# A change to a kernel

A Trainium2 kernel in Tile for eight cores. Each change is traced through the code before it is run; then its result is given, and at the end why.

## The inputs

From the reference program:

~~~python
kernel_name = 'mk_sandwich_d1_jaxref_r2_5a92f1'
~~~

The reference program's inputs, by name, type and shape, before any split over the cores:

~~~text
L0_attn_x: bfloat16 [2, 4096, 512]
L0_attn_W_qkvz: bfloat16 [512, 4096]
L0_attn_W_ba: bfloat16 [512, 16]
L0_attn_conv_w: bfloat16 [3072, 1, 4]
L0_attn_dt_bias: bfloat16 [8]
L0_attn_A_log: bfloat16 [8]
L0_attn_norm_weight: bfloat16 [128]
L0_attn_W_out: bfloat16 [1024, 512]
L0_ffn_weight: bfloat16 [512, 512]
L0_ffn_ln_gamma: bfloat16 [512]
L0_ffn_ln_beta: bfloat16 [512]
~~~

## The kernel

This version passes the check below.

~~~python
import concourse.bass as bass
import concourse.tile as tile
from concourse import mybir
BF = mybir.dt.bfloat16
F32 = mybir.dt.float32
ALU = mybir.AluOpType
ACTF = mybir.ActivationFunctionType
AX = mybir.AxisListType
PSUM = bass.MemoryType.PSUM
MESH = ("core_a", "core_b", "hbm")
GROUPS = [[0, 1, 2, 3, 4, 5, 6, 7]]
P = 128
NCH = (2, 4, 4, 4, 4, 4, 4, 4, 2)
NR = len(NCH)
HP = 300
TAIL = 1
LEVELS = (2, 4, 8, 16, 32, 64)
def input_shard_spec():
    return {
        "L0_attn_W_qkvz": (None, MESH),
        "L0_attn_W_ba": (None, MESH),
        "L0_attn_dt_bias": (MESH,),
        "L0_attn_A_log": (MESH,),
    }
def kernel(tc, ins, outs):
    nc = tc.nc
    ins = {k: v[tuple(slice(None) for _ in v.shape)] for k, v in ins.items()}
    x = ins["L0_attn_x"].flatten_outer_dims()
    out = outs[0]
    import contextlib
    with contextlib.ExitStack() as es:
        ep = lambda **k: es.enter_context(tc.tile_pool(**k))
        const = ep(name="const", bufs=1)
        big = ep(name="big", bufs=3)
        ln = ep(name="ln", bufs=2)
        un = ep(name="un", bufs=2)
        sc = ep(name="sc", bufs=2)
        po = ep(name="po", bufs=1)
        psA = ep(name="psA", bufs=2, space=PSUM)
        psC = ep(name="psC", bufs=1, space=PSUM)
        psP = ep(name="psP", bufs=1, space=PSUM)
        psI = ep(name="psI", bufs=2, space=PSUM)
        psS = ep(name="psS", bufs=1, space=PSUM)
        psO = ep(name="psO", bufs=1, space=PSUM)
        ident = const.tile([P, P], BF, name="ident")
        tri = const.tile([P, P], BF, name="tri")
        low = const.tile([P, P], BF, name="low")
        m1 = const.tile([P, P], BF, name="m1")
        ones = const.tile([P, P], BF, name="ones")
        onesf = const.tile([P, P], F32, name="onesf")
        nhalf = const.tile([P, 16], F32, name="nhalf")
        phalf = const.tile([P, 16], F32, name="phalf")
        nc.vector.memset(ones[:], 1.0)
        nc.vector.memset(onesf[:], 1.0)
        nc.vector.memset(nhalf[:], -0.5)
        nc.vector.memset(phalf[:], 0.5)
        nc.gpsimd.affine_select(ident[:], ones[:], pattern=[[1, P]], compare_op=ALU.is_equal, fill=0.0, base=0, channel_multiplier=-1)
        pid = nc.sync.partition_id()
        start = [sum(NCH[:g]) * P for g in range(NR)]
        rows = {n: pid * (32 * n) + (pid // 4) * (4096 - 128 * n) for n in sorted(set(NCH))}
        def own(g):
            return bass.ds(rows[NCH[g]] + start[g], 32 * NCH[g])
        wq = const.tile([P, 4, 512], BF, name="wq")
        nc.scalar.dma_start(out=wq[:], in_=ins["L0_attn_W_qkvz"].rearrange("(k p) n -> p k n", p=P))
        wba = const.tile([P, 4, 2], BF, name="wba")
        nc.scalar.dma_start(out=wba[:], in_=ins["L0_attn_W_ba"].rearrange("(k p) n -> p k n", p=P))
        every = {}
        def gather(g):
            w = 32 * NCH[g]
            xo = ln.tile([P, 512], BF, name="xo")[:w]
            nc.sync.dma_start(out=xo, in_=x[own(g), :])
            mv = ln.tile([P, 2], F32, name="mv")[:w]
            rs = ln.tile([P, 1], F32, name="rs")[:w]
            st = ln.tile([P, 6], F32, name="st")[:w]
            nc.vector.bn_stats(st, xo)
            nc.vector.bn_aggr(mv, st)
            nc.vector.tensor_scalar(rs, mv[:, 1:2], 1e-5, None, op0=ALU.add)
            nc.gpsimd.tensor_tensor(rs, rs, nhalf[:w, :1], op=ALU.pow)
            xn = ln.tile([P, 512], BF, name="xn")[:w]
            nc.vector.tensor_scalar(xn, xo, mv[:, 0:1], rs[:, 0:1], op0=ALU.subtract, op1=ALU.mult)
            pt = psP.tile([P, 4, w], BF, name="pt", tag="p")
            for k in range(4):
                nc.tensor.transpose(pt[:, k, :], xn[:, k * P : (k + 1) * P], ident[:w, :w])
            send = ln.tile([P, 4, w], BF, name="send")
            nc.scalar.copy(send[:], pt[:])
            ev = big.tile([P, 8, 4, w], BF, name="every")
            sv = send[:].rearrange("p k t -> p (k t)")
            evv = ev[:].rearrange("p r k t -> p r (k t)")
            with tc.collective(replica_groups=GROUPS, shared_outs=[evv], sems=1, stream=f"ag{g % 2}") as cc:
                (recv,) = cc.sems
                inc = cc.remote_dma_broadcast_einops(evv, sv, remote_sem=recv, repeat="R p f -> S p R f")
                cc.wait_inc(recv, inc, acquire=[evv])
            every[g] = ev
        def pieces(g, r):
            m, w = 4 // NCH[g], 32 * NCH[g]
            return [(every[g][:, r * m + i], slice(i * w, i * w + w)) for i in range(m)]
        gather(0)
        gather(1)
        nc.gpsimd.affine_select(tri[:], ones[:], pattern=[[1, P]], compare_op=ALU.is_ge, fill=0.0, base=0, channel_multiplier=-1)
        nc.gpsimd.affine_select(low[:], ones[:], pattern=[[-1, P]], compare_op=ALU.is_gt, fill=0.0, base=0, channel_multiplier=1)
        nc.vector.memset(m1[:], -1.0)
        maskb = const.tile([P, P], BF, name="maskb")
        nc.gpsimd.memset(maskb[:], 0.0)
        nc.gpsimd.affine_select(maskb[:], maskb[:], pattern=[[1, P]], compare_op=ALU.is_ge, fill=-1e30, base=0, channel_multiplier=-1)
        m1v = m1[:].rearrange("p (n two) -> p n two", two=2)
        nc.gpsimd.affine_select(m1v, m1v, pattern=[[2, 64], [1, 2]], compare_op=ALU.is_equal, fill=0.0, base=-1, channel_multiplier=-1)
        nc.vector.memset(m1v[:, :, 0], 0.0)
        mask = {}
        for b in LEVELS:
            mk = const.tile([P, 64], BF, name=f"mask{b}")
            nc.vector.memset(mk[:], -1.0)
            v = mk[:].rearrange("p (n b) -> p n b", b=b)
            nc.gpsimd.affine_select(v, v, pattern=[[-2 * b, 64 // b], [0, b]], compare_op=ALU.is_ge, fill=0.0, base=-b, channel_multiplier=1)
            nc.gpsimd.affine_select(v, v, pattern=[[2 * b, 64 // b], [0, b]], compare_op=ALU.is_ge, fill=0.0, base=2 * b - 1, channel_multiplier=-1)
            mask[b] = mk
        cwb = const.tile([P, 3, 4], BF, name="cwb")
        pid2 = nc.sync.partition_id()
        for s in range(3):
            nc.sync.dma_start(out=cwb[:, s, :], in_=ins["L0_attn_conv_w"][bass.ds(pid2 * P + s * 1024, P), 0, :])
        cwf = const.tile([P, 3, 4], F32, name="cwf")
        nc.vector.tensor_copy(cwf[:], cwb[:])
        diag = const.tile([P, 3, 4, P], BF, name="diag")
        for s in range(3):
            for j in range(4):
                nc.vector.tensor_scalar(diag[:, s, j, :], ident[:], cwf[:, s, j : j + 1], None, op0=ALU.mult)
        dtb = const.tile([P, 2], BF, name="dtb")
        nc.scalar.dma_start(out=dtb[:, 0:1], in_=ins["L0_attn_dt_bias"].unsqueeze(0).to_broadcast([P, 1]))
        nc.scalar.dma_start(out=dtb[:, 1:2], in_=ins["L0_attn_A_log"].unsqueeze(0).to_broadcast([P, 1]))
        dtf = const.tile([P, 2], F32, name="dtf")
        nc.vector.tensor_copy(dtf[:], dtb[:])
        nea = const.tile([P, 1], F32, name="nea")
        nc.scalar.activation(nea[:], dtf[:, 1:2], ACTF.Exp)
        nc.vector.tensor_scalar(nea[:], nea[:], -1.0, None, op0=ALU.mult)
        Yb = [const.tile([P, 8, P], BF, name=f"Y{b}") for b in LEVELS]
        for t in Yb:
            nc.vector.memset(t[:], 0.0)
        Sf = const.tile([P, 2, P], F32, name="Sf")
        nc.vector.memset(Sf[:], 0.0)
        Sb0 = sc.tile([P, 2, P], BF, name="Sb")
        nc.vector.memset(Sb0[:], 0.0)
        state = {"Sb": Sb0, "silu": None, "exp": None}
        def after(inst):
            return contextlib.nullcontext() if inst is None else tc.issue_after(inst.ins)
        def bc(ap):
            return ap.unsqueeze(2).to_broadcast([P, ap.shape[1], P])
        def bn(t, n):
            return t[:].unsqueeze(1).to_broadcast([P, n, P])
        late = {}
        def late_weights():
            wo = const.tile([P, 8, 512], BF, name="wo")
            nc.scalar.dma_start(out=wo[:], in_=ins["L0_attn_W_out"].rearrange("(h p) n -> p h n", p=P))
            nwb = const.tile([P, 1], BF, name="nwb")
            nc.scalar.dma_start(out=nwb[:], in_=ins["L0_attn_norm_weight"].unsqueeze(1))
            nwf = const.tile([P, 1], F32, name="nwf")
            nc.vector.tensor_copy(nwf[:], nwb[:])
            wos = wo
            nc.vector.tensor_scalar(wos[:], wo[:], nwf[:], None, op0=ALU.mult)
            wf = po.tile([P, 4, 512], BF, name="wf", tag="eo", bufs=2)
            nc.scalar.dma_start(out=wf[:], in_=ins["L0_ffn_weight"].rearrange("(k p) n -> p k n", p=P))
            lgb = const.tile([P, 2, 512], BF, name="lgb")
            nc.scalar.dma_start(out=lgb[:, 0, :], in_=ins["L0_ffn_ln_gamma"].unsqueeze(0).to_broadcast([P, 512]))
            nc.scalar.dma_start(out=lgb[:, 1, :], in_=ins["L0_ffn_ln_beta"].unsqueeze(0).to_broadcast([P, 512]))
            wsum = const.tile([P, 1], F32, name="wsum")
            nc.vector.tensor_reduce(wsum[:], wf[:].rearrange("p k n -> p (k n)"), axis=AX.X, op=ALU.add, apply_absolute_value=True)
            pb = psP.tile([P, 1], F32, name="pb", tag="p")
            nc.tensor.matmul(pb[:], lhsT=onesf[:], rhs=wsum[:], start=True, stop=True)
            fbeta = const.tile([P, 1], F32, name="fbeta")
            nc.vector.tensor_scalar(fbeta[:], pb[:], 1.0 / (512 * 512), None, op0=ALU.mult)
            thr = const.tile([P, 2], F32, name="thr")
            nc.vector.tensor_scalar(thr[:, 0:1], fbeta[:], 1e-5, 0.5, op0=ALU.add, op1=ALU.mult)
            nc.vector.tensor_scalar(thr[:, 1:2], fbeta[:], 1e-5, -0.5, op0=ALU.add, op1=ALU.mult)
            fb128 = const.tile([P, 1], F32, name="fb128")
            nc.vector.tensor_scalar(fb128[:], fbeta[:], 1.0 / 128.0, None, op0=ALU.mult)
            wneg = const.tile([P, 4, 512], BF, name="wneg")
            wt = wneg
            nc.vector.tensor_scalar(wneg[:], wf[:], thr[:, 1:2], None, op0=ALU.is_lt)
            nc.vector.scalar_tensor_tensor(wt[:], wf[:], thr[:, 0:1], wneg[:], op0=ALU.is_gt, op1=ALU.subtract)
            late.update(wos=wos, lgb=lgb, fb128=fb128, wt=wt)
        def scalars(g):
            n = NCH[g]
            m = 2 * n
            pba = psC.tile([P, m, 2], F32, name="pba", tag="c")
            for r in range(m):
                for e, part in pieces(g, r):
                    for k in range(4):
                        nc.tensor.matmul(pba[part, r, :], lhsT=e[:, k, :], rhs=wba[:, k, :], start=(k == 0), stop=(k == 3))
            xa = un.tile([P, m], F32, name="xa")
            nc.vector.tensor_scalar(xa[:], pba[:, :, 1], dtf[:, 0:1], None, op0=ALU.add)
            ab = un.tile([P, 2, m], F32, name="ab")
            nc.vector.scalar_tensor_tensor(ab[:, 0, :], xa[:], -1.0, xa[:], op0=ALU.mult, op1=ALU.max)
            nc.vector.tensor_copy(ab[:, 1, :], pba[:, :, 0])
            with contextlib.ExitStack() as st:
                if state["silu"] is not None:
                    st.enter_context(tc.issue_after(state["silu"].ins))
                if state["exp"] is None:
                    state["exp"] = nc.scalar.preload_act_table_set("natural_log_exp_and_others")
            with tc.issue_after(state["exp"].ins):
                nc.scalar.activation(ab[:], ab[:], ACTF.Exp, scale=-1.0)
                lnv = un.tile([P, m], F32, name="lnv")
                nc.scalar.activation(lnv[:], ab[:, 0, :], ACTF.Ln, bias=1.0)
                beta = un.tile([P, m], F32, name="beta")
                nc.vector.tensor_scalar(beta[:], ab[:, 1, :], 1.0, None, op0=ALU.add)
                nc.vector.reciprocal(beta[:], beta[:])
                nc.vector.scalar_tensor_tensor(xa[:], xa[:], 0.0, lnv[:], op0=ALU.max, op1=ALU.add)
                gb = un.tile([P, m], BF, name="gb")
                nc.vector.tensor_scalar(gb[:], xa[:], nea[:], None, op0=ALU.mult)
                pg = psC.tile([P, 3, m], F32, name="pg", tag="c")
                for q, w in enumerate((tri, low, ones)):
                    nc.tensor.matmul(pg[:, q, :], lhsT=w[:], rhs=gb[:], start=True, stop=True)
                ng = un.tile([P, m], F32, name="ng")
                nc.vector.tensor_scalar(ng[:], pg[:, 0, :], -1.0, None, op0=ALU.mult)
                eg = un.tile([P, 3, m], F32, name="eg", bufs=4)
                nc.scalar.activation(eg[:], pg[:], ACTF.Exp)
                neG = un.tile([P, m], BF, name="neG", bufs=4)
                nc.vector.tensor_scalar(neG[:], eg[:, 0, :], -1.0, None, op0=ALU.mult)
                D = un.tile([P, m, P], BF, name="D")
                EG = un.tile([P, m, P], BF, name="EG")
                last = None
                for hh in range(2):
                    pd = psC.tile([P, n, P], F32, name="pd", tag="c")
                    for t in range(n):
                        r = hh * n + t
                        with after(first if t else None):
                            mm = nc.tensor.matmul(pd[:, t, :], lhsT=gb[:, r : r + 1].to_broadcast([P, P]), rhs=tri[:], start=(t == 0), stop=True, skip_group_check=True)
                        first = first if t else mm
                    nc.scalar.activation(EG[:, hh * n : hh * n + n, :], pd[:], ACTF.Exp)
                    nc.tensor.matmul(pd[:], lhsT=ident[:], rhs=maskb[:].unsqueeze(1).to_broadcast([P, n, P]), start=False, stop=True, skip_group_check=True)
                    for t in range(n):
                        r = hh * n + t
                        last = nc.scalar.activation(D[:, r, :], pd[:, t, :], ACTF.Exp, bias=ng[:, r : r + 1])
            return dict(beta=beta, D=D, EG=EG, eG=eg[:, 0, :], eR=eg[:, 1, :], eL=eg[:, 2, :], neG=neG[:], mark=last)
        def project(g):
            ev = every[g]
            n = NCH[g]
            T_ = n * P
            pjs = [un.tile([P, 3, 516], BF, name="pj", tag=f"pj{b}") for b in range(2)]
            for b in range(2):
                if g == 0:
                    nc.vector.memset(pjs[b][:, :, 0:4], 0.0)
                else:
                    nc.vector.tensor_copy(pjs[b][:, :, 0:4], state["pj"][b][:, :, NCH[g - 1] * P : NCH[g - 1] * P + 4])
            state["pj"] = pjs
            for s in (1, 0, 2):
                for b in range(2):
                    pp = psA.tile([P, T_], F32, name="pp", tag="a")
                    for k in range(4):
                        nc.tensor.matmul(pp[:], lhsT=wq[:, k, s * P : (s + 1) * P], rhs=ev[:, b * 4 : b * 4 + 4, k, :], start=(k == 0), stop=(k == 3))
                    nc.scalar.copy(pjs[b][:, s, 4 : 4 + T_], pp[:])
            return pjs
        def proj(g, d, pjs, gate):
            n = NCH[g]
            m = 2 * n
            T_ = n * P
            state["exp"] = None
            last = g == NR - 1
            pso, to = (psA, "a") if last else (psO, "o")
            pss, ts = (psA, "a") if last else (psS, "s")
            kq = un.tile([P, m, 2, P], BF, name="kq")
            vT = un.tile([P, m, P], BF, name="vT", bufs=1)
            zs = un.tile([P, m, P], BF, name="zs", bufs=3)
            for s in (1, 0, 2):
                for b in range(2):
                    r0 = b * n
                    pc = psA.tile([P, T_], F32, name="pc", tag="a")
                    for j in range(4):
                        nc.tensor.matmul(pc[:], lhsT=diag[:, s, j, :], rhs=pjs[b][:, s, 1 + j : 1 + j + T_], start=(j == 0), stop=(j == 3))
                    dst = vT[:, r0 : r0 + n, :] if s == 2 else kq[:, r0 : r0 + n, 1 - s, :]
                    with tc.issue_after(gate.ins):
                        nc.scalar.activation(dst, pc[:].rearrange("p (t c) -> p t c", t=n), ACTF.Silu)
            for b in range(2):
                pz = psA.tile([P, n, P], F32, name="pz", tag="a")
                for t in range(n):
                    for e, part in pieces(g, b * n + t):
                        for k in range(4):
                            nc.tensor.matmul(pz[part, t, :], lhsT=e[:, k, :], rhs=wq[:, k, 384:512], start=(k == 0), stop=(k == 3))
                with tc.issue_after(gate.ins):
                    state["silu"] = nc.scalar.activation(zs[:, b * n : b * n + n, :], pz[:], ACTF.Silu)
            D = d["D"]
            sq = un.tile([P, 2, m, P], BF, name="sq", bufs=1)
            nn = []
            for s in range(2):
                nc.vector.tensor_tensor(sq[:, s], kq[:, :, s, :], kq[:, :, s, :], op=ALU.mult)
                pn = pso.tile([P, m], F32, name="pn", tag=to)
                for t in range(m):
                    nc.tensor.matmul(pn[:, t : t + 1], lhsT=sq[:, s, t, :], rhs=ones[:, 0:1], start=True, stop=True)
                e = un.tile([P, m], F32, name=("ke", "qe")[s], bufs=3)
                if s == 0:
                    nc.vector.tensor_scalar(e[:], pn[:], 1e-6, None, op0=ALU.add)
                    cc_ = un.tile([P, m], F32, name="cc")
                    nc.vector.reciprocal(cc_[:], e[:])
                    cb = un.tile([P, m], BF, name="cb")
                    nc.vector.tensor_tensor(cb[:], cc_[:], d["beta"][:], op=ALU.mult)
                    ec = un.tile([P, m], BF, name="ec")
                    nc.vector.tensor_tensor(ec[:], cb[:], d["eR"], op=ALU.mult)
                    sk = un.tile([P, m], F32, name="sk")
                    nc.gpsimd.tensor_tensor(sk[:], e[:], phalf[:, :m], op=ALU.pow)
                    nc.vector.tensor_tensor(D[:], D[:], bc(cb[:]), op=ALU.mult)
                else:
                    nc.vector.tensor_scalar(e[:], pn[:], 1e-6, 128e-6, op0=ALU.add, op1=ALU.mult)
                    qe = e
            kt = un.tile([P, m, P], BF, name="kt")
            kd = un.tile([P, m, P], BF, name="kd", bufs=3)
            vs = un.tile([P, m, P], BF, name="vs", bufs=3)
            ptk = pso.tile([P, m, P], BF, name="ptk", tag=to)
            for t in range(m):
                nc.tensor.transpose(ptk[:, t, :], kq[:, t, 0, :], ident[:])
            nc.scalar.copy(kt[:], ptk[:])
            A = un.tile([P, m, P], BF, name="A")
            at = un.tile([P, m, P], BF, name="at", bufs=3)
            U = un.tile([P, m, P], BF, name="U", bufs=3)
            for s, dst in ((0, A), (1, at)):
                for hh in range(2):
                    sl = slice(hh * n, hh * n + n)
                    pk = pss.tile([P, n, P], F32, name="pk", tag=ts)
                    for t in range(n):
                        r = hh * n + t
                        nc.tensor.matmul(pk[:, t, :], lhsT=kq[:, r, 0, :], rhs=kq[:, r, s, :], start=True, stop=True)
                    nc.vector.tensor_tensor(dst[:, sl, :], pk[:], D[:, sl, :], op=ALU.mult)
                if s == 0:
                    nc.vector.tensor_tensor(U[:], A[:], bn(m1, m), op=ALU.mult)
                    nc.gpsimd.affine_select(U[:], U[:], pattern=[[0, m], [1, P]], compare_op=ALU.not_equal, fill=1.0, base=0, channel_multiplier=-1)
            qg = un.tile([P, m, P], BF, name="qg", bufs=3)
            nc.vector.tensor_tensor(qg[:], kq[:, :, 1, :], d["EG"][:], op=ALU.mult)
            nc.vector.tensor_tensor(kd[:], kt[:], bc(ec[:]), op=ALU.mult)
            ptv = pso.tile([P, m, P], BF, name="ptv", tag=to)
            for t in range(m):
                nc.tensor.transpose(ptv[:, t, :], vT[:, t, :], ident[:])
            for t in range(m):
                nc.scalar.activation(vs[:, t, :], ptv[:, t, :], ACTF.Copy, scale=sk[:, t : t + 1])
            return dict(d, n=n, last=last, zs=zs, qe=qe, at=at, kd=kd, vs=vs, U=U, A=A, kt=kt, qg=qg)
        def invert(d):
            U, A, nch = d["U"], d["A"], d["n"]
            m = 2 * nch
            psI_, ti, sfx = (psA, "a", "z") if d["last"] else (psI, "i", "")
            T = un.tile([P, m, P], BF, name="T" + sfx, bufs=1)
            ptt = psI_.tile([P, m, P], BF, name="ptt", tag=ti)
            for t in range(m):
                nc.tensor.transpose(ptt[:, t, :], U[:, t, :], ident[:])
            nc.scalar.copy(T[:], ptt[:])
            for li, bs in enumerate(LEVELS):
                n = 64 // bs
                Y = Yb[li][:, :m]
                half = lambda ap, o: ap.rearrange("p t (n two c) -> p t n two c", two=2, c=bs)[:, :, :, o, :]
                py = psI_.tile([P, m, n, bs], F32, name="py", tag=ti)
                for t in range(m):
                    nc.tensor.matmul(py[:, t], lhsT=A[:, t, :], rhs=half(T[:], 0)[:, t], start=True, stop=True)
                if bs >= 32:
                    for i in range(n):
                        rows = slice((2 * i + 1) * bs, (2 * i + 2) * bs)
                        nc.scalar.mul(half(Y, 0)[rows, :, i, :], py[rows, :, i, :], -1.0)
                else:
                    nc.vector.tensor_tensor(half(Y, 0), py[:], mask[bs][:].rearrange("p (n c) -> p n c", c=bs).unsqueeze(1).to_broadcast([P, m, n, bs]), op=ALU.mult)
                pu = psI_.tile([P, m, n, bs], F32, name="pu", tag=ti)
                for t in range(m):
                    nc.tensor.matmul(pu[:, t], lhsT=Y[:, t, :], rhs=half(U[:], 1)[:, t], start=True, stop=True)
                if bs != 64:
                    pT = psI_.tile([P, m, n, bs], F32, name="pT", tag=ti)
                    if bs < 8:
                        nc.tensor.matmul(pT[:], lhsT=ident[:], rhs=half(T[:], 0), start=True, stop=False)
                    for t in range(m):
                        nc.tensor.matmul(pT[:, t], lhsT=U[:, t, :], rhs=half(Y, 0)[:, t], start=(bs >= 8), stop=(bs >= 8 or t == m - 1))
                    if bs < 8:
                        nc.scalar.copy(half(T[:], 0), pT[:])
                    elif bs < 32:
                        nc.vector.tensor_tensor(half(T[:], 0), pT[:], half(T[:], 0), op=ALU.add)
                    else:
                        for i in range(n):
                            new = slice((2 * i + 1) * bs, (2 * i + 2) * bs)
                            nc.scalar.copy(half(T[:], 0)[new, :, i, :], pT[new, :, i, :])
                if bs == 64:
                    nc.scalar.copy(U[0:64, :, 64:128], pu[0:64, :, 0, :])
                else:
                    nc.vector.tensor_tensor(half(U[:], 1), pu[:], half(U[:], 1), op=ALU.add)
            U2 = un.tile([P, m, P], BF, name="U2" + sfx, bufs=1)
            kc = un.tile([P, m, P], BF, name="kc")
            nc.vector.tensor_tensor(U2[:], U[:], bc(d["neG"]), op=ALU.mult)
            for hh in range(2):
                pkc = psI_.tile([P, nch, P], F32, name="pkc", tag=ti)
                for t in range(nch):
                    r = hh * nch + t
                    nc.tensor.matmul(pkc[:, t, :], lhsT=d["kt"][:, r, :], rhs=U2[:, r, :], start=True, stop=True)
                nc.scalar.copy(kc[:, hh * nch : hh * nch + nch, :], pkc[:])
            d["kc"] = kc
        def scan(d):
            n = d["n"]
            m = 2 * n
            hs = po.tile([P, m, P], BF, name="hs", bufs=2)
            h = un.tile([P, m, P], BF, name="h", bufs=1)
            hv = h[:].rearrange("p (b t) c -> p t b c", b=2)
            zv = d["zs"][:].rearrange("p (b t) c -> p t b c", b=2)
            ssq = un.tile([P, m], F32, name="ssq")
            for t in range(n):
                Sb = state["Sb"]
                W = psS.tile([P, 2, 2, P], F32, name="W", tag="s")
                first = nc.tensor.matmul(W[:, 0, 0, :], lhsT=d["U"][:, t, :], rhs=d["vs"][:, t, :], start=True, stop=False, skip_group_check=True)
                with after(first):
                    nc.tensor.matmul(W[:, 0, 1, :], lhsT=d["U"][:, n + t, :], rhs=d["vs"][:, n + t, :], start=False, stop=False, skip_group_check=True)
                    for b in range(2):
                        nc.tensor.matmul(W[:, 0, b, :], lhsT=d["kc"][:, b * n + t, :], rhs=Sb[:, b, :], start=False, stop=True, skip_group_check=True)
                y = sc.tile([P, 2, P], BF, name="y")
                nc.scalar.copy(y[:], W[:, 0])
                for b in range(2):
                    nc.tensor.matmul(W[:, 1, b, :], lhsT=d["kd"][:, b * n + t, :], rhs=y[:, b, :], start=False, stop=True, skip_group_check=True)
                nb = sc.tile([P, 2, P], BF, name="Sb")
                for b in range(2):
                    r = b * n + t
                    nc.vector.scalar_tensor_tensor(Sf[:, b, :], Sf[:, b, :], d["eL"][:, r : r + 1], W[:, 1, b, :], op0=ALU.mult, op1=ALU.add)
                nc.scalar.copy(nb[:], Sf[:])
                state["Sb"] = nb
                t2 = t % 2
                if t2 == 0:
                    O = psO.tile([P, 2, 2, P], F32, name="O", tag="o")
                for b in range(2):
                    with after(ofirst if t2 or b else None):
                        mm = nc.tensor.matmul(O[:, t2, b, :], lhsT=d["qg"][:, b * n + t, :], rhs=Sb[:, b, :], start=(t2 == 0 and b == 0), stop=False, skip_group_check=True)
                    if t2 == 0 and b == 0:
                        ofirst = mm
                    with after(ofirst):
                        nc.tensor.matmul(O[:, t2, b, :], lhsT=d["at"][:, b * n + t, :], rhs=y[:, b, :], start=False, stop=True, skip_group_check=True)
                if t2 == 1 or t == n - 1:
                    for tt in range(t - t2, t + 1):
                        for b in range(2):
                            r = b * n + tt
                            jk = sc.tile([P, P], BF, name="jk")
                            nc.scalar.activation(jk[:], O[:, tt % 2, b, :], ACTF.Square, accum_out=ssq[:, r : r + 1])
                    nc.vector.tensor_tensor(hv[:, t - t2 : t + 1], O[:, : t2 + 1], zv[:, t - t2 : t + 1], op=ALU.mult)
            s_ = un.tile([P, m], F32, name="s_")
            nc.vector.scalar_tensor_tensor(s_[:], ssq[:], 1.0 / 128.0, d["qe"][:], op0=ALU.mult, op1=ALU.add)
            sb = un.tile([P, m], BF, name="sb")
            nc.gpsimd.tensor_tensor(sb[:], s_[:], nhalf[:, :m], op=ALU.pow)
            ds_ = un.tile([P, m, P], BF, name="ds_", bufs=1)
            nc.vector.tensor_tensor(ds_[:], bn(ident, m), bc(sb[:]), op=ALU.mult)
            for b in range(2):
                pth = psO.tile([P, n, P], F32, name="pth", tag="o")
                for t in range(n):
                    nc.tensor.matmul(pth[:, t, :], lhsT=h[:, b * n + t, :], rhs=ds_[:, b * n + t, :], start=True, stop=True)
                nc.scalar.copy(hs[:, b * n : b * n + n, :], pth[:])
            return hs
        def exchange(g, hs):
            w = 32 * NCH[g]
            hr = po.tile([P, 8, w], BF, name="hr", bufs=2)
            hv = hs[:].rearrange("p r c -> p (r c)").rearrange("p (s w) -> p s w", s=8)
            with tc.collective(replica_groups=GROUPS, shared_outs=[hr[:]], sems=1, stream=f"a2a{g % 2}") as cc:
                (recv,) = cc.sems
                inc = cc.remote_dma_broadcast_einops(hr[:], hv, remote_sem=recv, rearrange="R p S f -> S p R f")
                cc.wait_inc(recv, inc, acquire=[hr[:]])
            return hr
        def post(g, hr):
            w = 32 * NCH[g]
            last = g == NR - 1
            psX, tx = (psC, "c") if last else (psP, "p")
            wos, lgb, fb128, wt = (late[k] for k in ("wos", "lgb", "fb128", "wt"))
            pa = psX.tile([P, 512], F32, name="pa", tag=tx)[:w]
            for r in range(8):
                nc.tensor.matmul(pa, lhsT=hr[:, r, :], rhs=wos[:, r, :], start=(r == 0), stop=(r == 7))
            st = po.tile([P, 6], F32, name="fst", bufs=2)[:w]
            mv = po.tile([P, 3, 2], F32, name="fmv", bufs=2)[:w]
            rr = po.tile([P, 8], F32, name="frr", bufs=2)[:w]
            nc.vector.bn_stats(st, pa)
            nc.vector.bn_aggr(mv[:, 0, :], st)
            nc.vector.tensor_scalar(rr[:, 0:1], mv[:, 0, 1:2], 1e-5, None, op0=ALU.add)
            nc.gpsimd.tensor_tensor(rr[:, 0:1], rr[:, 0:1], nhalf[:w, 0:1], op=ALU.pow)
            x1 = po.tile([P, 512], F32, name="x1", bufs=2)[:w]
            xr = po.tile([P, 512], BF, name="xr", bufs=2)[:w]
            nc.sync.dma_start(out=xr, in_=x[own(g), :])
            nc.vector.scalar_tensor_tensor(x1, pa, rr[:, 0:1], xr, op0=ALU.mult, op1=ALU.add)
            nc.vector.tensor_tensor(rr[:, 6:7], mv[:, 0, 0:1], rr[:, 0:1], op=ALU.mult)
            st2 = po.tile([P, 6], F32, name="fst2", bufs=2)[:w]
            nc.vector.bn_stats(st2, x1)
            nc.vector.bn_aggr(mv[:, 1, :], st2)
            nc.vector.tensor_scalar(rr[:, 1:2], mv[:, 1, 1:2], 1.0 + 1e-3, 1e-8, op0=ALU.mult, op1=ALU.add)
            nc.gpsimd.tensor_tensor(rr[:, 1:2], rr[:, 1:2], nhalf[:w, 0:1], op=ALU.pow)
            xn = po.tile([P, 512], F32, name="fxn", bufs=2)[:w]
            nc.vector.scalar_tensor_tensor(xn, x1, mv[:, 1, 0:1], lgb[:w, 0, :], op0=ALU.subtract, op1=ALU.mult)
            nc.vector.scalar_tensor_tensor(xn, xn, rr[:, 1:2], lgb[:w, 1, :], op0=ALU.mult, op1=ALU.add)
            nc.vector.tensor_reduce(rr[:, 2:3], xn, axis=AX.X, op=ALU.max, apply_absolute_value=True)
            nc.vector.reciprocal(rr[:, 3:4], rr[:, 2:3])
            nc.vector.tensor_scalar(rr[:, 3:4], rr[:, 3:4], 128.0, None, op0=ALU.mult)
            nc.vector.tensor_scalar(rr[:, 4:5], rr[:, 2:3], fb128[:w], None, op0=ALU.mult)
            xq = po.tile([P, 512], BF, name="xq", bufs=2)[:w]
            nc.vector.tensor_scalar(xn, xn, rr[:, 3:4], 128.0 - 1e-5, op0=ALU.mult, op1=ALU.min)
            nc.vector.tensor_scalar(xq, xn, -128.0 + 1e-5, None, op0=ALU.max)
            ptx = psX.tile([P, 4, w], BF, name="ptx", tag=tx)
            for k in range(4):
                nc.tensor.transpose(ptx[:, k, :], xq[:, k * P : (k + 1) * P], ident[:w, :w])
            xt = po.tile([P, 4, w], BF, name="xt", bufs=2)
            nc.scalar.copy(xt[:], ptx[:])
            py = psX.tile([P, 512], F32, name="pyf", tag=tx)[:w]
            for k in range(4):
                nc.tensor.matmul(py, lhsT=xt[:, k, :], rhs=wt[:, k, :], start=(k == 0), stop=(k == 3))
            st3 = po.tile([P, 6], F32, name="fst3", bufs=2)[:w]
            nc.vector.bn_stats(st3, py)
            nc.vector.bn_aggr(mv[:, 2, :], st3)
            nc.vector.tensor_tensor(rr[:, 5:6], rr[:, 4:5], rr[:, 4:5], op=ALU.mult)
            nc.vector.tensor_scalar(rr[:, 5:6], rr[:, 5:6], mv[:, 2, 1:2], 1e-5, op0=ALU.mult, op1=ALU.add)
            nc.gpsimd.tensor_tensor(rr[:, 5:6], rr[:, 5:6], nhalf[:w, 0:1], op=ALU.pow)
            nc.vector.tensor_tensor(rr[:, 5:6], rr[:, 5:6], rr[:, 4:5], op=ALU.mult)
            yo = po.tile([P, 512], F32, name="yo", tag="fxn", bufs=2)[:w]
            nc.vector.scalar_tensor_tensor(rr[:, 7:8], mv[:, 2, 0:1], rr[:, 5:6], rr[:, 6:7], op0=ALU.mult, op1=ALU.add)
            nc.vector.tensor_scalar(rr[:, 7:8], rr[:, 7:8], -1.0, None, op0=ALU.mult)
            nc.scalar.activation(yo, py, ACTF.Identity, bias=rr[:, 7:8], scale=rr[:, 5:6])
            ob = po.tile([P, 512], BF, name="ob", bufs=2)[:w]
            nc.vector.tensor_tensor(ob, yo, x1, op=ALU.add)
            eo = po.tile([P, 8, 512], BF, name="eo", bufs=2)[:w]
            with tc.collective(replica_groups=GROUPS, shared_outs=[eo], sems=1, stream=f"out{g % 2}") as cc:
                (recv,) = cc.sems
                inc = cc.remote_dma_broadcast_einops(eo, ob, remote_sem=recv, repeat="R p f -> S p R f")
                cc.wait_inc(recv, inc, acquire=[eo])
            for b in range(2):
                nc.sync.dma_start(out=out[b, start[g] : start[g] + 4 * w, :].rearrange("(r p) c -> p r c", p=w), in_=eo[:, b * 4 : b * 4 + 4, :])
        data = {}
        hsend = {}
        pre = {0: scalars(0)}
        pj = {0: project(0)}
        for step in range(NR + 3):
            d1 = pre.get(step)
            if 1 <= step < NR - 1:
                with tc.high_priority(offset=HP):
                    d1 = pre[step + 1] = scalars(step + 1)
            if 2 <= step + 2 < NR:
                gather(step + 2)
            stages = []
            if step >= 3:
                stages.append(lambda: post(step - 3, hsend.pop(step - 3)))
            if 2 <= step < NR + 2:
                stages.append(lambda: hsend.update({step - 2: exchange(step - 2, scan(data.pop(step - 2)))}))
            if 1 <= step <= NR:
                stages.append(lambda: invert(data[step - 1]))
            if 1 <= step < NR - 1:
                stages.append(lambda: pj.update({step + 1: project(step + 1)}))
            if step < NR:
                stages.append(lambda: data.update({step: proj(step, pre.pop(step), pj.pop(step), d1["mark"])}))
            for stage in stages if step < NR - TAIL else stages[::-1]:
                stage()
            if step == 0:
                pre[1] = scalars(1)
                pj[1] = project(1)
            if step == 1:
                late_weights()
~~~

## The check

Each version is built for the chip and then run in the instruction-level simulator with its race detector on. The run must end, and the outputs must be finite and agree with the reference within bounds. A version can fail by a data race, a semaphore race, a deadlock, NaN or inf, wrong values, a read of memory that it has not written, or a refusal by the build. The simulator fills memory that was never written with NaN and refuses most reads of bytes that still belong to an earlier tile. Tile gives a tile its slot at its first write; tiles of one tag take their slots in the order in which the code first writes them, while other ready work may be reordered; a deadlock over slots is found when the kernel is built.

## Change 1, to the kernel above

~~~diff
--- before.py
+++ after.py
@@ -119,8 +119,8 @@
             nc.sync.dma_start(out=cwb[:, s, :], in_=ins["L0_attn_conv_w"][bass.ds(pid2 * P + s * 1024, P), 0, :])
         cwf = const.tile([P, 3, 4], F32, name="cwf")
         nc.vector.tensor_copy(cwf[:], cwb[:])
-        diag = const.tile([P, 3, 4, P], BF, name="diag")
-        for s in range(3):
+        diag = const.tile([P, 2, 4, P], BF, name="diag")
+        for s in range(2):
             for j in range(4):
                 nc.vector.tensor_scalar(diag[:, s, j, :], ident[:], cwf[:, s, j : j + 1], None, op0=ALU.mult)
         dtb = const.tile([P, 2], BF, name="dtb")
@@ -261,9 +261,16 @@
             for s in (1, 0, 2):
                 for b in range(2):
                     r0 = b * n
-                    pc = psA.tile([P, T_], F32, name="pc", tag="a")
-                    for j in range(4):
-                        nc.tensor.matmul(pc[:], lhsT=diag[:, s, j, :], rhs=pjs[b][:, s, 1 + j : 1 + j + T_], start=(j == 0), stop=(j == 3))
+                    tap = lambda j: pjs[b][:, s, 1 + j : 1 + j + T_]
+                    if s < 2:
+                        pc = psA.tile([P, T_], F32, name="pc", tag="a")
+                        for j in range(4):
+                            nc.tensor.matmul(pc[:], lhsT=diag[:, s, j, :], rhs=tap(j), start=(j == 0), stop=(j == 3))
+                    else:
+                        pc = un.tile([P, T_], F32, name="vc")
+                        nc.gpsimd.tensor_scalar(pc[:], tap(0), cwf[:, s, 0:1], None, op0=ALU.mult)
+                        for j in range(1, 4):
+                            nc.gpsimd.scalar_tensor_tensor(pc[:], tap(j), cwf[:, s, j : j + 1], pc[:], op0=ALU.mult, op1=ALU.add)
                     dst = vT[:, r0 : r0 + n, :] if s == 2 else kq[:, r0 : r0 + n, 1 - s, :]
                     with tc.issue_after(gate.ins):
                         nc.scalar.activation(dst, pc[:].rearrange("p (t c) -> p t c", t=n), ACTF.Silu)
@@ -321,7 +328,7 @@
                     nc.gpsimd.affine_select(U[:], U[:], pattern=[[0, m], [1, P]], compare_op=ALU.not_equal, fill=1.0, base=0, channel_multiplier=-1)
             qg = un.tile([P, m, P], BF, name="qg", bufs=3)
             nc.vector.tensor_tensor(qg[:], kq[:, :, 1, :], d["EG"][:], op=ALU.mult)
-            nc.vector.tensor_tensor(kd[:], kt[:], bc(ec[:]), op=ALU.mult)
+            nc.gpsimd.tensor_tensor(kd[:], kt[:], bc(ec[:]), op=ALU.mult)
             ptv = pso.tile([P, m, P], BF, name="ptv", tag=to)
             for t in range(m):
                 nc.tensor.transpose(ptv[:, t, :], vT[:, t, :], ident[:])
@@ -429,7 +436,7 @@
             sb = un.tile([P, m], BF, name="sb")
             nc.gpsimd.tensor_tensor(sb[:], s_[:], nhalf[:, :m], op=ALU.pow)
             ds_ = un.tile([P, m, P], BF, name="ds_", bufs=1)
-            nc.vector.tensor_tensor(ds_[:], bn(ident, m), bc(sb[:]), op=ALU.mult)
+            (nc.vector if d["last"] else nc.gpsimd).tensor_tensor(ds_[:], bn(ident, m), bc(sb[:]), op=ALU.mult)
             for b in range(2):
                 pth = psO.tile([P, n, P], F32, name="pth", tag="o")
                 for t in range(n):
~~~

### Trace

1. Hunks in order.
   - (a) `diag` shrinks from [P, 3, 4, P] to [P, 2, 4, P], and its fill loop from three values of `s` to two. Pool `const`.
   - (b) In `proj`, `s < 2` keeps the four matmuls into `psA` tag "a". `s == 2` takes an SBUF tile `vc` (F32, pool `un`, bufs 2), with one `gpsimd.tensor_scalar` and three `gpsimd.scalar_tensor_tensor`. `Silu` then reads either `pc`.
   - (c) The `kd` multiply moves from VectorE to GpSimd.
   - (d) The `ds_` multiply moves to GpSimd unless `d["last"]`.
   - No semaphore, collective or DMA line changes.

2. Does anything still index `diag` at `s == 2`? The only reader is `lhsT=diag[:, s, j, :]`, now under `if s < 2`. The loop `for s in (1, 0, 2)` reaches it with 1 and 0 only, both filled by `for s in range(2)`. `cwf` keeps [P, 3, 4] and is filled whole by `tensor_copy(cwf[:], cwb[:])` after three DMAs, so `cwf[:, 2, j : j + 1]` is written before its first read.

3. Does the new arithmetic equal the old convolution? A diagonal `lhsT` gives out[p, t] = the sum over j of cwf[p, 2, j] * pj[p, 2, 1 + j + t]. The new code starts with `tap(0)` times `cwf[:, s, 0:1]`, then for j = 1, 2, 3 does `(tap(j) mult cwf_j) add pc`. The taps are identical: starts 1, 2, 3, 4.
   - For n = 2, T_ = 256 and the last tap ends at 260 of 516. For n = 4, T_ = 512 and it ends at 516, the exact row end.
   - `cwf` holds bf16 values widened, so rounding them into `diag` lost nothing, and the sum remains fp32. At most summation rounding differs.
   - The lambda captures `s` and `b`, but it is called inside the same iteration, so late binding does no harm.

4. Are the columns read by `tap` written? `project(g)` writes columns 0:4 for every `s` by memset or by copying the previous tail, and `nc.scalar.copy(pjs[b][:, s, 4 : 4 + T_], pp[:])` writes the rest for s = 2 too. Everything in 1 : 4 + T_ is covered, and Tile orders the Pool reads after those writers.

5. Operand legality. GpSimd may not touch PSUM, as the Trainium skill's PSUM page states. `tap(j)` lies in `un`, `cwf` in `const`, and `pc` in this branch is `un.tile`: all SBUF. For `kd`: `kt`, `ec` and `kd` are `un` tiles; `ptk` was already evacuated to `kt` by ScalarE. For `ds_`: `ident`, `sb` and `ds_` are SBUF. The shapes [P, m, P] agree with the stride-zero broadcasts. `scalar_tensor_tensor` is new on GpSimd here; the Trainium skill does not say that the engine lacks it, nor does it list it, so this remains a residual build risk.

6. Is the in-place `pc` update ordered? The three accumulations read and write `pc` at equal addresses, element by element. The Trainium skill's GPSIMD page warns that consecutive Pool instructions are no barrier between Q7 cores. Here each core consumes only partitions it wrote, and Tile tracks the read-after-write on `pc` as well. For `kd` and `ds_`, the Pool output goes to TensorE through Tile's dependencies. `sb` is a Pool `pow` result read by the next Pool op on the same partitions.

7. Slots of `vc`. Proj 0 takes slot 0 (b = 0) and slot 1 (b = 1); proj 1 needs slot 0 back, released by `Silu` b = 0 of proj 0. That `Silu` waits for `gate`, the last Exp of `scalars(step + 1)`, which does not use `vc`, and for `vT`. `vT` has one buffer, released by the previous step's `ptv` transposes. None of these needs a later `vc`, so steps 0, 4 and 8 chain forward only.
   - Could psA tag "a" now stall? The two v allocations vanish; the order is still pc ×4, then pz ×2, each released by an ACT read behind the same gate.
   - `pj` for step + 2 waits for taps of `proj(step)`, which are written earlier in the program. At step 8 the stages reverse, but `proj(8)` then comes first, with `pj` 8 already made at step 7.

8. Pool queue order: can `kd` block something it needs? `kd` needs `kt` (ACT) and `ec` (VectorE), whose inputs are earlier `pn`, `beta` and `eR`. The Pool `pow` for `sk` and the `affine_select` on `U` precede it in text and do not depend on `kd`. Its 3 buffers are released by older scans. `ds_` needs `sb`; its one buffer is released by the preceding scan's `pth` matmuls. No back edge appears.

9. Does `d["last"]` exist in `scan`? `proj` returns `dict(d, n=n, last=last, ...)`, and `invert` already uses it.

10. Space is tight, so bytes per partition before the change, with 32-byte padding:
    - `const`: 38176 (Y 12288, wo 8192, wq 4096, wneg 4096, diag 3072, lgb 2048, Sf 1024, the rest 3360).
    - `big`: 3 × 8192 = 24576. `ln`: 2 × 3168 = 6336. `sc`: 2 × 1280 = 2560.
    - `po`: eo 16384, hs 4096, hr 4096, x1 4096, fxn 4096, xr, xq, xt and ob 2048 each, small 320: 41280.
    - `un`: pj 12416, kq 8192, the six three-buffer tiles 36864, D, EG, kt, A and kc 20480, sq 4096, vT, T, U2, h and ds_ 10240, the z tiles 2048, small 1600: 95936.
    - Total 208864. The change adds 2 × 2048 for `vc` and removes 1024 from `diag`: 211936. The SBUF page gives about 208 KiB usable, about 212,800, leaving about 900 bytes. It fits narrowly.

11. Does the ScalarE `Silu` accept the SBUF fp32 source? ScalarE reads SBUF or PSUM, and `pc[:].rearrange("p (t c) -> p t c", t=n)` splits a contiguous row of T_ = n·128. The gate concerns ACT order only.

12. Weighing. No ordering, value or coverage fault was found. The riskiest new access is the in-place GpSimd accumulation into `vc`; `pc = un.tile([P, T_], F32, name="vc")` puts it in legal memory and the tap bounds close it. The remaining doubts are the margin of about 900 bytes and the builder's acceptance of `scalar_tensor_tensor` on GpSimd, both of which would be a build refusal. The forecast is a pass.

Verdict before the run: it passes the check (chance of passing: 80 in 100).

### Result

The version was refused by the build.

~~~text
ValueError: I-438: Engine Pool is invalid for TensorScalarPtr instruction. Must be DVE. A scalar_tensor_tensor runs only on the Vector engine (DVE), and the compiler refuses the program. Use nc.vector.scalar_tensor_tensor
~~~

## Trying a fix

The build refuses a TensorScalarPtr instruction on Pool and names `scalar_tensor_tensor` as an operation for the Vector engine alone. The only such calls on Pool are in the new `else` branch of `proj`: `nc.gpsimd.scalar_tensor_tensor` for j = 1, 2, 3, hence three per b and six per call of `proj`. Steps 5 and 12 left this acceptance open as a build risk. The accumulation needs an engine that has the fused operation. VectorE keeps the fp32 `pc` in place without a product tile, whereas separate Pool multiplies and adds through another fp32 [P, 512] tile would need 2048 bytes against step 10's margin of about 900. Every other printed `scalar_tensor_tensor` is already on `nc.vector`; the moved `kd` and `ds_` lines are `tensor_tensor`.

~~~diff
--- before.py
+++ after.py
@@ -271,5 +271,5 @@
                         nc.gpsimd.tensor_scalar(pc[:], tap(0), cwf[:, s, 0:1], None, op0=ALU.mult)
                         for j in range(1, 4):
-                            nc.gpsimd.scalar_tensor_tensor(pc[:], tap(j), cwf[:, s, j : j + 1], pc[:], op0=ALU.mult, op1=ALU.add)
+                            nc.vector.scalar_tensor_tensor(pc[:], tap(j), cwf[:, s, j : j + 1], pc[:], op0=ALU.mult, op1=ALU.add)
                     dst = vT[:, r0 : r0 + n, :] if s == 2 else kq[:, r0 : r0 + n, 1 - s, :]
                     with tc.issue_after(gate.ins):
~~~

The three taps become VectorE instructions with the same operands, so the named refusal goes, and the convolution stays out of PSUM. Tile orders them after the Pool write of tap 0 and before `Silu`. No bytes are added. What remains is whether Pool accepts `tensor_scalar` with the pointer scalar `cwf[:, s, 0:1]`, which the message's second sentence does not name, and the narrow SBUF margin. A pass is likely. Chance of passing: 85 in 100.

The patched version passed the check.

The run confirms that the refusal came from the three fused steps on Pool: with them on VectorE the version passes, and Pool's `tensor_scalar` with its `cwf` scalar is accepted. The patched version was not run on a chip. The patch cures the fault, but gives up Pool for three of the four taps. "would need 2048 bytes" does not rule out Pool: one slot for `vc` would pay for the product tile.

## Why change 1 failed

The rule that decides is that a fused `scalar_tensor_tensor` exists only on the Vector engine; it comes from the build's message. Before the change, diagonal matmuls on TensorE did this convolution, so no fused operation was asked of Pool.

The build refuses this version, so no program exists and nothing reaches a chip.

The trace in hindsight. Step 5 met the right operation and left it as "a residual build risk". It had checked memory and shapes, which do not decide whether an engine has an instruction, and step 12 forecast a pass. The printed code gave a warning: every `scalar_tensor_tensor` in the passing kernel is `nc.vector.scalar_tensor_tensor`, while its Pool computation uses only `tensor_tensor`, `memset` and `affine_select`. That raised the risk without proving it. Step 5 also left `gpsimd.tensor_scalar`, equally new on Pool, unexamined; the patched version keeps it, and the build accepted it.

Step 7 misnames the gate at the ends. It is the mark of `scalars(step + 1)` only for steps 1 to 7; at steps 0 and 8, `d1 = pre.get(step)` gives that step's own mark. It also omits that at step 8 `pso` and `pss` use tag "a" as well. Neither touches the refusal. The byte totals of step 10 recount correctly.

To carry over. When a change moves work to `nc.gpsimd`, check each instruction kind for that engine as well as its memory; a fused `scalar_tensor_tensor` is Vector only, by this message, while separate `tensor_scalar` and `tensor_tensor` passed on Pool here.
